# A change to a kernel

A Trainium2 kernel in raw Bass. Each change is traced through the code before it is run; then its result is given, and at the end why.

## The inputs

From the reference program:

~~~python
kernel_name = 'mk_cond_seq_d2_seqx_r4_63f1ce'
~~~

The reference program's inputs, by name, type and shape:

~~~text
x: float32 [64, 64, 256]
cond_256: float32 [64, 64]
L0_cond_attn_gamma_w: float32 [256, 64]
L0_cond_attn_beta_w: float32 [256, 64]
L0_cond_W_q: float32 [256, 256]
L0_cond_W_k: float32 [256, 256]
L0_cond_W_v: float32 [256, 256]
L0_cond_W_o: float32 [256, 256]
L0_cond_attn_alpha_w: float32 [256, 64]
L0_cond_ffn_gamma_w: float32 [256, 64]
L0_cond_ffn_beta_w: float32 [256, 64]
L0_cond_gate_w: float32 [1024, 256]
L0_cond_hidden_w: float32 [1024, 256]
L0_cond_out_w: float32 [256, 1024]
L0_cond_out_b: float32 [256]
L0_cond_ffn_alpha_w: float32 [256, 64]
L1_cond_weight: float32 [256]
L1_cond_bias: float32 [256]
L1_cond_lin_w: float32 [256, 64]
L1_cond_lin_b: float32 [256]
~~~

## The kernel

This version passes the check below. Parts that the changes do not touch are left out, as marked.

~~~python
from contextlib import ExitStack
import numpy as np
import concourse.bass as bass
from concourse import mybir
F32, F32R, BF16, I32 = mybir.dt.float32, mybir.dt.float32r, mybir.dt.bfloat16, mybir.dt.int32
ALU, ACT, AX = mybir.AluOpType, mybir.ActivationFunctionType, mybir.AxisListType
P = 128
B, L, D = 64, 64, 256
HEADS, DH = 16, 16
DT = 64
HID = 4 * D
KD = D // P
SEQ = 8
TOK = SEQ * L
GROUPS = B // SEQ
TT = TOK // P
G = 2
J = 4
CH = HID // P
SCALE = (HEADS / D) ** 0.5
EPS_RMS, EPS_LN = 1e-6, 1e-5
NEWTON = 3
LD_TABLE = 16 * 3
LD_SHIFT = 16 * 5
SETUP_TANH, SETUP_SHIFT = 1, 5
ZEROED = 3
RSQRT_MAGIC = float(0x5F3759DF)
TABLES = ("attn_gamma", "attn_beta", "attn_alpha", "ffn_gamma", "ffn_beta", "ffn_alpha")
GA, BA, AA, GF, BF, AF = range(6)
C_ID, C_PAR, C_NEG, C_BLK, C_ONE, C_ROW, C_SEL = 0, 128, 130, 134, 166, 198, 202
C_END = C_SEL + G * SEQ * 2
def shape_constants():
    c = np.zeros((P, C_END), np.float32)
    p = np.arange(P)
    c[p, C_ID + p] = 1
    c[p, C_PAR + (p // DH) % 2] = 1
    c[p, C_NEG + p % J] = -1
    for e in range(2):
        c[64 * e:64 * e + 64, C_BLK + DH * e:C_BLK + DH * e + DH] = 1
    c[:, C_ONE:C_ONE + 32] = 1
    for t in range(TT):
        c[32 * t, C_ROW + t] = 1
    for r in range(P):
        c[r, C_SEL + 2 * ((r % 64) // J) + r // 64] = 1
    return c
def build(nc, x, xT, condT, tabT, linT, linb, lnw, lnb, wqkT, wvT, woT, ghT, outT, outb_dram,
          consts, out):
    with ExitStack() as ctx:
        def sb(name, shape, dt=F32):
            return ctx.enter_context(nc.sbuf_tensor(name, shape, dt))
        def sem(name):
            return ctx.enter_context(nc.semaphore(name))
        cst = sb("cst", [P, C_END])
        sel = sb("sel", [P, G * SEQ, P], BF16)
        row = sb("row", [P, TT, P])
        identb = sb("identb", [P, 64], BF16)
        wqk = sb("wqk", [P, 2, KD, 2 * D], F32R)
        wv = sb("wv", [P, KD, D])
        wo = sb("wo", [P, 2, KD, D], F32R)
        gh = sb("gh", [P, 2, KD, 2 * HID], F32R)
        wout = sb("wout", [P, 2, CH, D], F32R)
        outb = sb("outb", [P, KD])
        tabs = sb("tabs", [P, len(TABLES), KD, B])
        w2 = sb("w2", [P, D])
        xtok = sb("xtok", [P, TT, D])
        xres = sb("xres", [P, KD, TOK])
        xn = sb("xn", [P, KD, TOK])
        xs = sb("xs", [P, 2, KD, TOK], F32R)
        qT = sb("qT", [P, G, TOK])
        kTb = sb("kTb", [P, G, TOK], BF16)
        qpar = sb("qpar", [P, G, SEQ, 2, L], BF16)
# ... lines 72 to 74 left out
        vblk = sb("vblk", [P, SEQ, G * J, 2, DH])
# ... lines 76 to 79 left out
        work_c = sb("work_c", [P, 2, TOK])
# ... lines 81 to 90 left out
        nt1 = sb("nt1", [P, 3, 2, TT])
        nt2 = sb("nt2", [P, 3, P])
        banks = ctx.enter_context(nc.psum_tensor("banks", [P, 8, 512], F32))
        shift_dram = nc.dram_tensor("shift_dram", [B, D], F32, kind="Internal").ap()
        ident = cst[:, C_ID:C_ID + P]
        setup_area = pt[0:DT].rearrange("p b j q -> p (b j q)")
        n_tab = len(TABLES) * D
        tabw = setup_area[:, 0:n_tab].rearrange("p (t n) -> p t n", n=D)
        linw = setup_area[:, n_tab:n_tab + D]
        cond = setup_area[:, n_tab + D:n_tab + D + B]
        lnw_b, lnb_b, linb_b = final[:, 0, :], final[:, 1, :], final[:, 2, :]
        cvec = final[:, 3, :]
        v_psum = banks[:, 6:8, :].rearrange("p k (b j d) -> p (k b) j d", b=4, d=DH)
        max_t = banks[:, 6, :].bitcast(BF16)[:, 0:L]
        ld_tables, ld_wv, ld_lin, ld_x, ld_res, ld_shift = map(
            sem, ("ld_tables", "ld_wv", "ld_lin", "ld_x", "ld_res", "ld_shift"))
        ld_stage = (sem("ld_stage0"), sem("ld_stage1"))
        kpair_moved, qpair_moved, out_stored, shift_stored = map(
            sem, ("kpair_moved", "qpair_moved", "out_stored", "shift_stored"))
        zeroed, selectors_ready = sem("zeroed"), sem("selectors_ready")
        tables_mm, shift_mm, tables_ready, identb_ready, setup_dve, setup_act = map(
            sem, ("tables_mm", "shift_mm", "tables_ready", "identb_ready", "setup_dve", "setup_act"))
        stage_hi, stage_lo = sem("stage_hi"), sem("stage_lo")
        k_mm, q_mm, v_mm, s_mm, mt_mm, st_mm, den_mm, o_mm, xt_mm, op_mm, ss_mm, rb_mm, gate_mm, hidden_mm, out_mm, ft_mm = map(
            sem, ("k_mm", "q_mm", "v_mm", "s_mm", "mt_mm", "st_mm", "den_mm", "o_mm", "xt_mm", "op_mm", "ss_mm",
                  "rb_mm", "gate_mm", "hidden_mm", "out_mm", "ft_mm"))
        k_ready, q_ready, v_ready, max_ready, negmax_ready, p_ready = map(
            sem, ("k_ready", "q_ready", "v_ready", "max_ready", "negmax_ready", "p_ready"))
        nt1_set, x_stats, norm1_steps, xs_scaled, xn_gamma, xn_beta, xs_hi, xs_lo = map(
            sem, ("nt1_set", "x_stats", "norm1_steps", "xs_scaled", "xn_gamma", "xn_beta", "xs_hi", "xs_lo"))
        o_steps, o_hi, o_lo, x2_steps, sq_ready, x2_gamma = map(
            sem, ("o_steps", "o_hi", "o_lo", "x2_steps", "sq_ready", "x2_gamma"))
        norm2_steps, x2n_steps, x2s_hi, x2s_lo = map(
            sem, ("norm2_steps", "x2n_steps", "x2s_hi", "x2s_lo"))
        tanh_ready, h_steps, h_hi, h_lo = map(sem, ("tanh_ready", "h_steps", "h_hi", "h_lo"))
        x2_kept, x3_steps, x3_tok, ln_stats, final_steps = map(
            sem, ("x2_kept", "x3_steps", "x3_tok", "ln_stats", "final_steps"))
        stage = (work_b, work_d)
        def ktiles(a):
            return a.rearrange("(k p) n -> p k n", p=P)
        chunks = [(ktiles(wqkT), wqk[:, 0], wqk[:, 1]), (ktiles(woT), wo[:, 0], wo[:, 1])]
        EARLY = len(chunks)
        for k in range(KD):
            for h in range(2):
                cols = slice(HID * h, HID * h + HID)
                chunks.append((ktiles(ghT)[:, k, cols], gh[:, 0, k, cols], gh[:, 1, k, cols]))
        for h in range(2):
# ... lines 138 to 144 left out
        def cut_in_slot(c):
            return range(EARLY + 2 * (c - 3), EARLY + 2 * (c - 2)) if 3 <= c <= 5 else ()
        def later(g):
            return not isinstance(g, int) or g > 0
        def table(t, g, m=None):
            if m is not None:
                return tabs[:, t, m, bass.ds(g * SEQ, SEQ)].unsqueeze(2).to_broadcast([P, SEQ, L])
            return tabs[:, t, :, bass.ds(g * SEQ, SEQ)].unsqueeze(3).to_broadcast([P, KD, SEQ, L])
        def by_seq(ap):
            return ap.rearrange("p k (b t) -> p k b t", b=SEQ)
        def by_token(ap):
            return ap.rearrange("p (b t) -> p b t", b=SEQ)
# ... lines 157 to 160 left out
        passes = [(k, a, b) for a, b in ((0, 0), (1, 0), (0, 1)) for k in range(KD)]
        RS = 1 + 3 * NEWTON
        N2 = 1 + RS
        XS, LS = 2 * TT + 2, 2 * TT + 1
# ... lines 165 to 167 left out
        def _(sp):
            def load_stage(n):
                if n >= 2:
                    sp.wait_ge(stage_hi, n - 1)
                    sp.wait_ge(stage_lo, n - 1)
                sp.dma_start(stage_view(n), chunks[n][0]).then_inc(ld_stage[n % 2], 16)
            def load_x(g):
                if later(g):
                    sp.wait_ge(xt_mm, g)
                sp.dma_start(xtok[:, :, :], x_v[g]).then_inc(ld_x, 16)
            def load_res(g):
                if later(g):
                    sp.wait_ge(x2_steps, 2 * g)
                sp.dma_start(xres[:, :, :], xT_v[g]).then_inc(ld_res, 16)
            def load_shift(f):
                if later(f):
                    sp.wait_ge(final_steps, FS * f)
                for b in range(2):
                    sp.dma_start(shift[64 * b:64 * b + 64, :, :],
                                 shift_v[f][b:b + 1].to_broadcast([L, TT, D])).then_inc(ld_shift, 16)
            def move_pairs(g):
                sp.wait_ge(k_ready, 3 * g + 1)
                for j in range(J):
                    r = slice(32 * j, 32 * j + 32)
                    sp.dma_start(kpair[r, :, j, :], kTb[r, :, :]).then_inc(kpair_moved, 16)
                sp.wait_ge(q_ready, 3 * g + 1)
                for j in range(J):
                    r = slice(32 * j, 32 * j + 32)
                    sp.dma_start(qpair[r, :, j, :], qT[r, :, :]).then_inc(qpair_moved, 16)
            def store(f):
                sp.wait_ge(final_steps, FS * f + FS)
                sp.dma_start(out_v[f], final[:, :, :]).then_inc(out_stored, 16)
            load_x(0)
            sp.dma_start(tabw, tabT).then_inc(ld_tables, 16)
            sp.dma_start(cond, condT).then_inc(ld_tables, 16)
            sp.dma_start(cst[:, :], consts).then_inc(ld_tables, 16)
            load_stage(0)
            sp.dma_start(wv[:, :, :], ktiles(wvT)).then_inc(ld_wv, 16)
            sp.dma_start(linw, linT).then_inc(ld_lin, 16)
            for dst, src in ((lnw_b, lnw), (lnb_b, lnb), (linb_b, linb)):
                sp.dma_start(dst, src.to_broadcast([P, D])).then_inc(ld_lin, 16)
            sp.dma_start(outb[:, :], outb_dram).then_inc(ld_lin, 16)
            for n in range(1, EARLY + 2):
                load_stage(n)
            sp.wait_ge(setup_dve, SETUP_SHIFT)
            sp.dma_start(shift_dram, cvec[0:B]).then_inc(shift_stored, 16)
            sp.wait_ge(zeroed, ZEROED)
            move_pairs(0)
            load_x(1)
# ... lines 217 to 222 left out
            move_pairs(1)
            def step(i, first=False):
                load_x(i + 1)
                load_res(i)
# ... lines 227 to 242 left out
                sp.wait_ge(final_steps, FS * (GROUPS - 1) + TT + TT // 2 * (h + 1))
                sp.dma_start(out_v[GROUPS - 1][:, tiles], final[:, tiles, :]).then_inc(out_stored, 16)
            sp.wait_ge(out_stored, 16 * (GROUPS + 1))
        @block.tensor
        def _(pe):
            mm = nc.tensor.matmul
            def setup_tables():
                pe.wait_ge(ld_tables, LD_TABLE)
                for t in range(len(TABLES)):
                    for k in range(KD):
                        c = (t * KD + k) * B
                        last = mm(banks[:, c // 512, c % 512:c % 512 + B], tabw[:, t, P * k:P * k + P], cond,
                                  start=True, stop=True)
                last.then_inc(tables_mm, 1)
            def setup_shift():
                pe.wait_ge(ld_lin, LD_SHIFT)
                mm(banks[0:B, 2, 0:D], cond, linw, start=True, stop=True).then_inc(shift_mm, 1)
            def transpose_x(g):
                pe.wait_ge(xs_scaled, g + 1)
                if later(g):
                    pe.wait_ge(p_ready, 4 * g)
                for k in range(KD):
                    for t in range(TT):
                        last = nc.tensor.transpose(banks[:, 4 + k, P * t:P * t + P],
                                                   xtok[:, t, P * k:P * k + P], ident)
                last.then_inc(xt_mm, 1)
            def project_qk(g, which, done):
                for m in range(G):
                    c = D * which + P * m
                    for n, (k, a, b) in enumerate(passes):
                        if b and m == 0:
                            pe.wait_ge(xs_lo, g + 1)
                        last = mm(banks[:, 4 + m, :], wqk[:, a, k, c:c + P], xs[:, b, k, :],
                                  start=(n == 0), stop=(n == 5))
                last.then_inc(done, 1)
            def k_proj(g):
                pe.wait_ge(xs_hi, g + 1)
                project_qk(g, 1, k_mm)
            def q_proj(g):
                pe.wait_ge(k_ready, 3 * g + 3)
                project_qk(g, 0, q_mm)
            def v_proj(g):
                if later(g):
                    pe.wait_ge(x2_steps, 2 * g)
                    pe.wait_ge(norm2_steps, N2 * (g - 1) + 1)
                for b in range(SEQ):
                    for k in range(KD):
                        for e in range(2):
                            wcols = wv[:, k, :].rearrange("p (j e d) -> p j e d", e=2, d=DH)[:, :, e, :]
                            last = mm(banks[64 * e:64 * e + 64, 6 + b // 4, P * (b % 4):P * (b % 4) + P],
                                      xn[:, k, L * b:L * b + L], wcols, start=(k == 0), stop=(k == KD - 1))
                last.then_inc(v_mm, 1)
            def scores_for_max(g, n):
                if n == 0:
                    pe.wait_ge(v_ready, 2 * g + 2)
                    pe.wait_ge(kpair_moved, 64 * g + 64)
                    pe.wait_ge(q_ready, 3 * g + 3)
                else:
                    pe.wait_ge(max_ready, 4 * g + n - 1)
                h, base = n // 2, 6 - 2 * (n % 2)
                for i in range(4):
                    b = 4 * (n % 2) + i
                    last = mm(banks[:, base + i // 2, 256 * (i % 2):256 * (i % 2) + 256], qpar[:, h, b],
                              kpair[:, h, :, L * b:L * b + L], start=True, stop=True)
                last.then_inc(s_mm, 1)
            def transpose_max(g):
                for e in range(2):
                    r = slice(64 * e, 64 * e + 64)
                    last = nc.tensor.transpose(max_t[r, :], smax[r, :], identb[r, :])
                last.then_inc(mt_mm, 1)
            def scores(g, n, alternate=False):
                h, base = n // 2, 2 if alternate and n % 2 else 4
                if n == 0:
                    pe.wait_ge(negmax_ready, g + 1)
                    pe.wait_ge(qpair_moved, 64 * g + 64)
                elif not alternate:
                    pe.wait_ge(p_ready, 4 * g + n)
                elif n >= 2:
                    pe.wait_ge(p_ready, 4 * g + n - 1)
                for i in range(4):
                    b = 4 * (n % 2) + i
                    dst = banks[:, base + i // 2, 256 * (i % 2):256 * (i % 2) + 256]
                    mm(dst, kpar[:, h, b], qpair[:, h, :, L * b:L * b + L], start=True, stop=False)
                    last = mm(dst, sel[:, SEQ * h + b], negmax[:, :, :], start=False, stop=True)
                last.then_inc(st_mm, 1)
            def attend(g, h):
                pe.wait_ge(p_ready, 4 * g + 2 * h + 2)
                if h:
                    pe.wait_ge(o_steps, 4 * g + 2)
                for j in range(J):
                    last = mm(banks[32 * j:32 * j + 32, 7, :], cst[:, C_BLK:C_BLK + 32], pt[:, :, j, :],
                              start=True, stop=True)
                last.then_inc(den_mm, 1)
                for b in range(SEQ):
                    for j in range(J):
                        last = mm(banks[32 * j:32 * j + 32, 6, L * b:L * b + L], vblk[:, b, J * h + j],
                                  pt[:, b, j, :], start=True, stop=True)
                last.then_inc(o_mm, 1)
            def o_proj(g):
                pe.wait_ge(o_hi, 2 * g + 2)
                pe.wait_ge(o_lo, 2 * g + 2)
                for m in range(KD):
                    for n, (k, a, b) in enumerate(passes):
                        last = mm(banks[:, 6 + m, :], wo[:, a, k, P * m:P * m + P], os_[:, b, k, :],
                                  start=(n == 0), stop=(n == 5))
                last.then_inc(op_mm, 1)
            def square_sums(g):
                pe.wait_ge(sq_ready, g + 1)
# ... lines 351 to 362 left out
            def gate_hidden(f, c, alternate=False):
                base, back = (2 + 2 * (c % 2), 2) if alternate else (2, 1)
                if c == 0:
                    pe.wait_ge(x2s_hi, KD * f + 1)
                    if later(f):
                        pe.wait_ge(x3_tok, f)
                elif c >= back:
                    pe.wait_ge(h_steps, 2 * CH * f + 2 * (c - back) + 1)
                steps = [(part, n) for part in range(2) for n in range(6)]
                if c == 0:
                    steps.sort(key=lambda step: step[1] >= 4)
                for part, n in steps:
                    k, a, b = passes[n]
                    if c >= back and part and n == 0:
                        pe.wait_ge(h_steps, 2 * CH * f + 2 * (c - back) + 2)
                    if c == 0 and part == 0 and n == 1:
                        pe.wait_ge(x2s_hi, KD * f + KD)
                    if c == 0 and part == 0 and n >= 4:
                        pe.wait_ge(x2s_lo, KD * f + k + 1)
                    w = HID * part + P * c
                    last = mm(banks[:, base + part, :], gh[:, a, k, w:w + P], x2s[:, b, k, :],
                              start=(n == 0), stop=(n == 5))
                    if n == 5:
                        last.then_inc((gate_mm, hidden_mm)[part], 1)
            def ffn_out(f, c):
                pe.wait_ge(h_hi, CH * f + c + 1)
                pe.wait_ge(h_lo, CH * f + c + 1)
                for m in range(KD):
                    for a, b in ((0, 0), (1, 0), (0, 1)):
                        last = mm(banks[:, m, :], wout[:, a, c, P * m:P * m + P], hs[:, c % 2, b, :],
                                  start=(c == 0 and a == b == 0), stop=(c == CH - 1 and b == 1))
                last.then_inc(out_mm, 1)
# ... lines 395 to 402 left out
            def head(g, norm2=True, ln=True):
                if ln:
                    square_sums(g - 1)
                k_proj(g)
                if ln:
                    ffn_out(g - 2, CH - 1)
                elif norm2:
                    square_sums(g - 1)
                v_proj(g)
                if norm2:
                    spread_rms(g - 1)
                if ln:
                    transpose_out(g - 2)
                q_proj(g)
            def main(g, fed=True, more=True):
                f = g - 1
                if fed:
                    gate_hidden(f, 0)
                scores_for_max(g, 0)
                scores_for_max(g, 1)
                if fed:
                    gate_hidden(f, 1)
                    ffn_out(f, 0)
                scores_for_max(g, 2)
                scores_for_max(g, 3)
                if fed:
                    gate_hidden(f, 2)
                pe.wait_ge(max_ready, 4 * g + 4)
                if fed:
                    ffn_out(f, 1)
                transpose_max(g)
                if fed:
                    gate_hidden(f, 3)
                    scores(g, 0)
                    ffn_out(f, 2)
                    gate_hidden(f, 4)
                    scores(g, 1)
                    ffn_out(f, 3)
                    attend(g, 0)
                    scores(g, 2)
                    gate_hidden(f, 5)
                    scores(g, 3)
                    ffn_out(f, 4)
                    attend(g, 1)
                    gate_hidden(f, 6)
                else:
                    for n in range(3):
                        scores(g, n, alternate=True)
                    attend(g, 0)
                    scores(g, 3, alternate=True)
                    attend(g, 1)
                if more:
                    transpose_x(g + 1)
                if fed:
                    ffn_out(f, 5)
                o_proj(g)
                if fed:
                    gate_hidden(f, 7)
                    ffn_out(f, 6)
            setup_tables()
            transpose_x(0)
            setup_shift()
            pe.wait_ge(ld_wv, 16)
            pe.wait_ge(stage_lo, 1)
            pe.wait_ge(stage_hi, 1)
            head(0, norm2=False, ln=False)
            pe.wait_ge(selectors_ready, 2)
            pe.wait_ge(identb_ready, 2)
            main(0, fed=False)
            head(1, ln=False)
            pe.wait_ge(stage_hi, len(chunks))
            pe.wait_ge(stage_lo, len(chunks))
            main(1)
            head(2)
# ... lines 477 to 493 left out
        def _(act):
            def cut_hi(n):
                act.wait_ge(ld_stage[n % 2], 16 * (n // 2 + 1))
                nc.scalar.activation(chunks[n][1], stage_view(n), ACT.Copy).then_inc(stage_hi, 1)
            def xs_split(g):
                act.wait_ge(xn_beta, g + 1)
                nc.scalar.activation(xs[:, 0], xn[:, :, :], ACT.Copy).then_inc(xs_hi, 1)
            def k_out(g):
                act.wait_ge(k_mm, g + 1)
                nc.scalar.activation(kTb[:, :, :], banks[:, 4:6, :], ACT.Copy).then_inc(k_ready, 1)
                for e in range(2):
                    nc.scalar.activation(kpar[:, :, :, e, :], by_seq(banks[:, 4:6, :]), ACT.Copy,
                                         scale=cst[:, C_PAR + e:C_PAR + e + 1]).then_inc(k_ready, 1)
            def v_out(g):
                act.wait_ge(v_mm, g + 1)
                for e in range(2):
                    r = slice(64 * e, 64 * e + 64)
                    nc.scalar.activation(vblk[r, :, :, e, :], v_psum[r], ACT.Copy).then_inc(v_ready, 1)
            def tanh(f, c, base=2):
                act.wait_ge(gate_mm, CH * f + c + 1)
                if c == 0 and later(f):
                    act.wait_ge(x3_steps, X3 * f)
                if c >= 2 or later(f):
                    act.wait_ge(h_lo, CH * f + c - 1)
                nc.scalar.activation(act_t[:, c % 2, :], banks[:, base, :], ACT.Tanh, scale=0.5)\
                    .then_inc(tanh_ready, 1)
            def hidden_hi(f, c):
                act.wait_ge(h_steps, 2 * CH * f + 2 * c + 2)
                if c >= 2 or later(f):
                    act.wait_ge(out_mm, CH * f + c - 1)
                nc.scalar.activation(hs[:, c % 2, 0, :], act_t[:, c % 2, :], ACT.Copy).then_inc(h_hi, 1)
            def exp(g, n, base=4):
                act.wait_ge(st_mm, 4 * g + n + 1)
                if n >= 2 or later(g):
                    act.wait_ge(o_mm, 2 * g + n // 2)
                b = 4 * (n % 2)
                nc.scalar.activation(pt[:, b:b + 4].rearrange("p b j q -> p (b j q)"),
                                     banks[:, base:base + 2, :].rearrange("p k n -> p (k n)"), ACT.Exp,
                                     scale=SCALE).then_inc(p_ready, 1)
            def o_split(g, h):
                act.wait_ge(o_steps, 4 * g + 2 * h + 2)
                nc.scalar.activation(os_[:, 0, h, :], work_c[:, 1, :], ACT.Copy).then_inc(o_hi, 1)
            def square(g):
                act.wait_ge(x2_steps, 2 * g + 2)
                act.wait_ge(o_lo, 2 * g + 2)
                nc.scalar.activation(work_c[:, :, :], x2[:, :, :], ACT.Square).then_inc(sq_ready, 1)
            def x2_split(g):
                for k in range(KD):
                    act.wait_ge(x2n_steps, 2 * KD * g + KD + k + 1)
                    nc.scalar.activation(x2s[:, 0, k], work_b[:, k, :], ACT.Copy).then_inc(x2s_hi, 1)
            def copy_x3(f):
                act.wait_ge(ft_mm, f + 1)
                if later(f):
                    act.wait_ge(out_stored, 16 * f)
                nc.scalar.activation(final[:, :, :].rearrange("p t n -> p (t n)"),
                                     banks[:, 2:4, :].rearrange("p k n -> p (k n)"), ACT.Copy)\
                    .then_inc(x3_tok, 1)
            def keep_x2(f):
                if later(f):
                    act.wait_ge(ft_mm, f)
                nc.scalar.activation(work_d[:, :, :], x2[:, :, :], ACT.Copy).then_inc(x2_kept, 1)
            def feed(f, c, base=2):
                tanh(f, c, base)
                hidden_hi(f, c)
            def head(g, norm2=True, ln=True):
                k_out(g)
                v_out(g)
                if ln:
                    copy_x3(g - 2)
                if norm2:
                    x2_split(g - 1)
                    keep_x2(g - 1)
            def main(g, fed=True, more=True):
                f = g - 1
                def fill(c):
                    if fed:
                        feed(f, c)
                    else:
                        for n in cut_in_slot(c):
                            cut_hi(n)
                for c in range(4):
                    fill(c)
                odd = 4 if fed else 2
                exp(g, 0)
                fill(4)
                exp(g, 1, odd)
                exp(g, 2)
                o_split(g, 0)
                fill(5)
                exp(g, 3, odd)
                o_split(g, 1)
                fill(6)
                if more:
                    xs_split(g + 1)
                if fed:
                    tanh(f, 7)
                square(g)
                if fed:
                    hidden_hi(f, 7)
            cut_hi(0)
            xs_split(0)
            cut_hi(1)
            act.wait_ge(setup_dve, SETUP_TANH)
            nc.scalar.activation(cvec[0:B], cvec[0:B], ACT.Tanh).then_inc(setup_act, 1)
            act.wait_ge(zeroed, 1)
            head(0, norm2=False, ln=False)
            main(0, fed=False)
            head(1, ln=False)
            act.wait_ge(shift_stored, 16)
            main(1)
            head(2)
# ... lines 605 to 614 left out
        def _(dve):
            V = nc.vector
            def rsqrt(steps, n, v, y, t):
# ... lines 618 to 620 left out
                for r in range(NEWTON):
                    V.tensor_tensor(t, y, y, ALU.mult).then_inc(steps, 1)
                    dve.wait_ge(steps, n + 3 * r + 2)
                    V.scalar_tensor_tensor(out=t, in0=t, scalar=-0.5, in1=v, op0=ALU.mult, op1=ALU.mult)\
                        .then_inc(steps, 1)
                    dve.wait_ge(steps, n + 3 * r + 3)
                    V.scalar_tensor_tensor(out=y, in0=t, scalar=1.5, in1=y, op0=ALU.add, op1=ALU.mult)\
                        .then_inc(steps, 1)
                    dve.wait_ge(steps, n + 3 * r + 4)
            def setup_tables():
                dve.wait_ge(ld_tables, LD_TABLE)
                for e in range(2):
                    V.tensor_copy(identb[64 * e:64 * e + 64, :], ident[64 * e:64 * e + 64, 64 * e:64 * e + 64])\
                        .then_inc(identb_ready, 1)
                dve.wait_ge(tables_mm, 1)
                n = len(TABLES) * KD * B
                V.tensor_copy(tabs[:, :, :, :].rearrange("p t k b -> p (t k b)"),
                              banks[:, 0:2, :].rearrange("p k n -> p (k n)")[:, 0:n]).then_inc(tables_ready, 1)
            def setup_shift():
                dve.wait_ge(ld_lin, LD_SHIFT)
                dve.wait_ge(shift_mm, 1)
                V.tensor_tensor(cvec[0:B], banks[0:B, 2, 0:D], linb_b[0:B], ALU.add).then_inc(setup_dve, 1)
                V.tensor_tensor(w2[:, :], lnw_b, lnw_b, ALU.mult).then_inc(setup_dve, 1)
                dve.wait_ge(setup_act, 1)
                V.tensor_tensor(cvec[0:B], cvec[0:B], lnb_b[0:B], ALU.add).then_inc(setup_dve, 1)
                dve.wait_ge(setup_dve, 3)
                V.tensor_tensor(cvec[0:B], cvec[0:B], lnw_b[0:B], ALU.mult).then_inc(setup_dve, 1)
                dve.wait_ge(setup_dve, 4)
                V.tensor_tensor(cvec[0:B], cvec[0:B], lnb_b[0:B], ALU.add).then_inc(setup_dve, 1)
            def cut_lo(n):
                dve.wait_ge(stage_hi, n + 1)
                V.tensor_tensor(chunks[n][2], stage_view(n), chunks[n][1].bitcast(F32), ALU.subtract)\
                    .then_inc(stage_lo, 1)
            def stats_x(g):
                dve.wait_ge(ld_x, 16 * g + 16)
                for t in range(TT):
                    V.bn_stats(stat[:, 0, t, :], xtok[:, t, :]).then_inc(x_stats, 1)
                dve.wait_ge(x_stats, XS * g + TT)
                V.memset(nt1[:, 2, 0, :], 0.0)
                for t in range(TT):
                    V.bn_aggr(mv[:, 0, t, :], stat[:, 0, t, :]).then_inc(x_stats, 1)
                dve.wait_ge(x_stats, XS * g + 2 * TT)
                V.tensor_tensor(nt1[:, 2, 0, :], mv[:, 0, :, 0], mv[:, 0, :, 0], ALU.mult).then_inc(x_stats, 1)
                dve.wait_ge(x_stats, XS * g + 2 * TT + 1)
                V.scalar_tensor_tensor(out=nt1[:, 0, 0, :], in0=nt1[:, 2, 0, :], scalar=EPS_RMS,
                                       in1=mv[:, 0, :, 1], op0=ALU.add, op1=ALU.add).then_inc(x_stats, 1)
            def stats_x3(f, tile=lambda t: final[:, t, :]):
                for t in range(TT):
# ... lines 669 to 673 left out
                dve.wait_ge(ln_stats, LS * f + 2 * TT)
                V.tensor_scalar(nt1[:, 0, 1, :], mv[:, 1, :, 1], EPS_LN, None, ALU.add).then_inc(ln_stats, 1)
            def rsqrt_both(n):
                v, y, t = (nt1[:, i].rearrange("p a t -> p (a t)") for i in range(3))
                rsqrt(norm1_steps, RS * n, v, y, t)
            def scale_xn(g):
                dve.wait_ge(xt_mm, g + 1)
                V.tensor_tensor(by_seq(xn[:, :, :]), by_seq(banks[:, 4:6, :]), table(GA, g), ALU.mult)\
                    .then_inc(xn_gamma, 1)
            def q_out(g):
                dve.wait_ge(q_mm, g + 1)
                V.tensor_copy(qT[:, :, :], banks[:, 4:6, :]).then_inc(q_ready, 1)
                dve.wait_ge(q_ready, 3 * g + 1)
                for e in range(2):
                    V.tensor_scalar(qpar[:, :, :, e, :], by_seq(qT[:, :, :]),
                                    cst[:, C_PAR + e:C_PAR + e + 1], None, ALU.mult).then_inc(q_ready, 1)
            def max_over_keys(g, n):
                dve.wait_ge(s_mm, 4 * g + n + 1)
                base = 6 - 2 * (n % 2)
                V.tensor_reduce(smax[:, 16 * n:16 * n + 16],
                                banks[:, base:base + 2, :].rearrange("p k (r c) -> p (k r) c", c=L),
                                AX.X, ALU.max).then_inc(max_ready, 1)
            def negate_max(g):
                dve.wait_ge(mt_mm, g + 1)
                V.tensor_tensor(negmax[:, :, :], max_t.unsqueeze(1).to_broadcast([P, J, L]),
                                cst[:, C_NEG:C_NEG + J].unsqueeze(2).to_broadcast([P, J, L]), ALU.mult)\
                    .then_inc(negmax_ready, 1)
            def normalise(g, h):
                dve.wait_ge(den_mm, 2 * g + h + 1)
                V.reciprocal(work_c[:, 0, :], banks[:, 7, :]).then_inc(o_steps, 1)
                dve.wait_ge(o_steps, 4 * g + 2 * h + 1)
                dve.wait_ge(o_mm, 2 * g + h + 1)
                if h:
                    dve.wait_ge(o_hi, 2 * g + 1)
                    dve.wait_ge(o_lo, 2 * g + 1)
                V.tensor_tensor(work_c[:, 1, :], banks[:, 6, :], work_c[:, 0, :], ALU.mult).then_inc(o_steps, 1)
            def residual1(g):
                dve.wait_ge(op_mm, g + 1)
                dve.wait_ge(ld_res, 16 * g + 16)
                V.tensor_tensor(by_seq(work_b[:, :, :]), by_seq(banks[:, 6:8, :]), table(AA, g), ALU.mult)\
                    .then_inc(x2_steps, 1)
                dve.wait_ge(x2_steps, 2 * g + 1)
                V.tensor_tensor(x2[:, :, :], work_b[:, :, :], xres[:, :, :], ALU.add).then_inc(x2_steps, 1)
            def norm2(g):
                v, y, t = (nt2[:, i, :] for i in range(3))
                dve.wait_ge(ss_mm, g + 1)
                V.tensor_scalar(v, banks[:, 7, 0:P], 1.0 / D, EPS_RMS, ALU.mult, ALU.add).then_inc(norm2_steps, 1)
                dve.wait_ge(norm2_steps, N2 * g + 1)
                rsqrt(norm2_steps, N2 * g + 1, v, y, t)
# ... lines 723 to 761 left out
            def head(g, norm2_=True, ln=True):
                if norm2_:
                    norm2(g - 1)
                if ln:
                    residual2(g - 2)
                if norm2_:
                    scale_x2(g - 1)
                q_out(g)
            def main(g, fed=True, more=True, ln=True):
                f = g - 1
                def fill(c):
                    if fed:
                        feed(f, c)
                    else:
                        for n in cut_in_slot(c):
                            cut_lo(n)
                fill(0)
                max_over_keys(g, 0)
                max_over_keys(g, 1)
                fill(1)
                max_over_keys(g, 2)
                max_over_keys(g, 3)
                fill(2)
                negate_max(g)
                if more:
                    stats_x(g + 1)
                fill(3)
                if ln:
                    dve.wait_ge(x3_tok, g - 1)
                    stats_x3(g - 2)
                if more:
                    dve.wait_ge(x_stats, XS * (g + 2))
                if ln:
                    dve.wait_ge(ln_stats, LS * (g - 1))
                rsqrt_both(g + 1)
                fill(4)
                if ln:
                    finish(g - 2)
                normalise(g, 0)
                fill(5)
                normalise(g, 1)
                fill(6)
                if more:
                    scale_xn(g + 1)
                residual1(g)
                fill(7)
            V.memset(nt1[:, :, :, :], 1.0).then_inc(nt1_set, 1)
            dve.wait_ge(nt1_set, 1)
            stats_x(0)
            dve.wait_ge(x_stats, XS)
            rsqrt_both(0)
            setup_tables()
            dve.wait_ge(tables_ready, 1)
            scale_xn(0)
            cut_lo(0)
            cut_lo(1)
            setup_shift()
            head(0, norm2_=False, ln=False)
            main(0, fed=False, ln=False)
            head(1, ln=False)
            main(1, ln=False)
            head(2)
            with dve.Fori(2, GROUPS - 1) as i:
# ... lines 825 to 840 left out
            def in_banks(t):
                return banks[:, 2 + t // 2, 256 * (t % 2):256 * (t % 2) + D]
# ... lines 843 to 849 left out
        def _(pool):
            tt = nc.gpsimd.tensor_tensor
            def scale_x(g):
                pool.wait_ge(norm1_steps, RS * g + RS)
                tt(xtok[:, :, :], xtok[:, :, :], nt1[:, 1, 0, :].unsqueeze(2).to_broadcast([P, TT, D]),
                   ALU.mult).then_inc(xs_scaled, 1)
            def shift_xn(g):
                pool.wait_ge(xn_gamma, g + 1)
                tt(by_seq(xn[:, :, :]), by_seq(xn[:, :, :]), table(BA, g), ALU.add).then_inc(xn_beta, 1)
            def xs_split(g):
                pool.wait_ge(xs_hi, g + 1)
                tt(xs[:, 1], xn[:, :, :], xs[:, 0].bitcast(F32), ALU.subtract).then_inc(xs_lo, 1)
            def o_split(g, h):
                pool.wait_ge(o_hi, 2 * g + h + 1)
                tt(os_[:, 1, h, :], work_c[:, 1, :], os_[:, 0, h, :].bitcast(F32), ALU.subtract).then_inc(o_lo, 1)
            def x2_by_gamma(g):
                pool.wait_ge(x2_steps, 2 * g + 2)
                tt(by_seq(work_b[:, :, :]), by_seq(x2[:, :, :]), table(GF, g), ALU.mult).then_inc(x2_gamma, 1)
            def x2_split(g):
                for k in range(KD):
                    pool.wait_ge(x2s_hi, KD * g + k + 1)
                    tt(x2s[:, 1, k], work_b[:, k, :], x2s[:, 0, k].bitcast(F32), ALU.subtract).then_inc(x2s_lo, 1)
            def hidden_lo(f, c):
                pool.wait_ge(h_hi, CH * f + c + 1)
                tt(hs[:, c % 2, 1, :], act_t[:, c % 2, :], hs[:, c % 2, 0, :].bitcast(F32), ALU.subtract)\
                    .then_inc(h_lo, 1)
            def main(g, fed=True, more=True):
                f = g - 1
                def fill(c):
                    if fed:
                        hidden_lo(f, c)
                for c in range(5):
                    fill(c)
                    if more and c == 3:
                        scale_x(g + 1)
                o_split(g, 0)
                fill(5)
                o_split(g, 1)
                fill(6)
                if more:
                    shift_xn(g + 1)
                    xs_split(g + 1)
                x2_by_gamma(g)
                fill(7)
            nc.gpsimd.memset(vblk[:, :, :, :, :], 0.0).then_inc(zeroed, 1)
            nc.gpsimd.memset(kpair[:, :, :, :], 0.0).then_inc(zeroed, 1)
            scale_x(0)
            pool.wait_ge(tables_ready, 1)
            shift_xn(0)
            xs_split(0)
            nc.gpsimd.memset(qpair[:, :, :, :], 0.0).then_inc(zeroed, 1)
            nc.gpsimd.tensor_copy(sel[:, :, :].rearrange("p c (e k) -> p (c e) k", e=2),
                                  cst[:, C_SEL:C_SEL + 2 * G * SEQ].unsqueeze(2).to_broadcast([P, 2 * G * SEQ, L]))\
                .then_inc(selectors_ready, 1)
            nc.gpsimd.tensor_copy(row[:, :, :], cst[:, C_ROW:C_ROW + TT].unsqueeze(2).to_broadcast([P, TT, P]))\
# ... lines 905 to 916 left out
def kernel(x, cond_256, L1_cond_weight, L1_cond_bias, L1_cond_lin_w, L1_cond_lin_b, **w):
    import concourse.bacc as bacc
    from concourse.bass_utils import run_bass_kernel_spmd
    def layer0(name):
        return np.asarray(w["L0_cond_" + name])
# ... lines 922 to 931 left out
        wqkT=np.concatenate([layer0("W_q").T, layer0("W_k").T], axis=1),
        wvT=layer0("W_v").T,
        woT=layer0("W_o").T,
# ... lines 935 to 941 left out
    args = [nc.dram_tensor(k, a.shape, mybir.dt.from_np(a.dtype), kind="ExternalInput").ap()
            for k, a in arrays.items()]
    args.append(nc.dram_tensor("y", (B, L, D), F32, kind="ExternalOutput").ap())
# ... lines 945 to 948 left out
~~~

## The check

Each version is built for the chip and then run in the instruction-level simulator with its race detector on. The run must end, and the outputs must be finite and agree with the reference within bounds. A version can fail by a data race, a semaphore race, a deadlock, NaN or inf, wrong values, a read of memory that it has not written, or a refusal by the build. The simulator fills memory that was never written with NaN and refuses most reads of bytes that still belong to an earlier tile.

## Change 1, to the kernel above

~~~diff
--- before.py
+++ after.py
@@ -27,6 +27,7 @@
 RSQRT_MAGIC = float(0x5F3759DF)
 TABLES = ("attn_gamma", "attn_beta", "attn_alpha", "ffn_gamma", "ffn_beta", "ffn_alpha")
 GA, BA, AA, GF, BF, AF = range(6)
+FIRST_TABLES, OTHER_TABLES = (GA, BA), (AA, GF, BF, AF)
 C_ID, C_PAR, C_NEG, C_BLK, C_ONE, C_ROW, C_SEL = 0, 128, 130, 134, 166, 198, 202
 C_END = C_SEL + G * SEQ * 2
 def shape_constants():
@@ -55,7 +56,7 @@
         row = sb("row", [P, TT, P])
         identb = sb("identb", [P, 64], BF16)
         wqk = sb("wqk", [P, 2, KD, 2 * D], F32R)
-        wv = sb("wv", [P, KD, D])
+        wv = sb("wv", [P, 2, KD, D], F32R)
         wo = sb("wo", [P, 2, KD, D], F32R)
         gh = sb("gh", [P, 2, KD, 2 * HID], F32R)
         wout = sb("wout", [P, 2, CH, D], F32R)
@@ -100,10 +101,10 @@
         cond = setup_area[:, n_tab + D:n_tab + D + B]
         lnw_b, lnb_b, linb_b = final[:, 0, :], final[:, 1, :], final[:, 2, :]
         cvec = final[:, 3, :]
-        v_psum = banks[:, 6:8, :].rearrange("p k (b j d) -> p (k b) j d", b=4, d=DH)
+        v_kept, v_swapped = (a[:, :, :].rearrange("p k n -> p (k n)") for a in (xn, work_c))
         max_t = banks[:, 6, :].bitcast(BF16)[:, 0:L]
-        ld_tables, ld_wv, ld_lin, ld_x, ld_res, ld_shift = map(
-            sem, ("ld_tables", "ld_wv", "ld_lin", "ld_x", "ld_res", "ld_shift"))
+        ld_tables, ld_lin, ld_x, ld_res, ld_shift = map(
+            sem, ("ld_tables", "ld_lin", "ld_x", "ld_res", "ld_shift"))
         ld_stage = (sem("ld_stage0"), sem("ld_stage1"))
         kpair_moved, qpair_moved, out_stored, shift_stored = map(
             sem, ("kpair_moved", "qpair_moved", "out_stored", "shift_stored"))
@@ -114,8 +115,8 @@
         k_mm, q_mm, v_mm, s_mm, mt_mm, st_mm, den_mm, o_mm, xt_mm, op_mm, ss_mm, rb_mm, gate_mm, hidden_mm, out_mm, ft_mm = map(
             sem, ("k_mm", "q_mm", "v_mm", "s_mm", "mt_mm", "st_mm", "den_mm", "o_mm", "xt_mm", "op_mm", "ss_mm",
                   "rb_mm", "gate_mm", "hidden_mm", "out_mm", "ft_mm"))
-        k_ready, q_ready, v_ready, max_ready, negmax_ready, p_ready = map(
-            sem, ("k_ready", "q_ready", "v_ready", "max_ready", "negmax_ready", "p_ready"))
+        k_ready, q_ready, v_out, v_moved, v_ready, max_ready, negmax_ready, p_ready = map(
+            sem, ("k_ready", "q_ready", "v_out", "v_moved", "v_ready", "max_ready", "negmax_ready", "p_ready"))
         nt1_set, x_stats, norm1_steps, xs_scaled, xn_gamma, xn_beta, xs_hi, xs_lo = map(
             sem, ("nt1_set", "x_stats", "norm1_steps", "xs_scaled", "xn_gamma", "xn_beta", "xs_hi", "xs_lo"))
         o_steps, o_hi, o_lo, x2_steps, sq_ready, x2_gamma = map(
@@ -128,7 +129,7 @@
         stage = (work_b, work_d)
         def ktiles(a):
             return a.rearrange("(k p) n -> p k n", p=P)
-        chunks = [(ktiles(wqkT), wqk[:, 0], wqk[:, 1]), (ktiles(woT), wo[:, 0], wo[:, 1])]
+        chunks = [(ktiles(w), parts[:, 0], parts[:, 1]) for w, parts in ((wqkT, wqk), (wvT, wv), (woT, wo))]
         EARLY = len(chunks)
         for k in range(KD):
             for h in range(2):
@@ -190,7 +191,13 @@
                 for j in range(J):
                     r = slice(32 * j, 32 * j + 32)
                     sp.dma_start(kpair[r, :, j, :], kTb[r, :, :]).then_inc(kpair_moved, 16)
-                sp.wait_ge(q_ready, 3 * g + 1)
+                sp.wait_ge(v_out, g + 1)
+                if later(g):
+                    sp.wait_ge(ss_mm, g)
+                for e in range(2):
+                    sp.dma_start(v_swapped[64 * e:64 * e + 64], v_kept[64 - 64 * e:128 - 64 * e])\
+                        .then_inc(v_moved, 16)
+                sp.wait_ge(q_ready, 6 * g + 2)
                 for j in range(J):
                     r = slice(32 * j, 32 * j + 32)
                     sp.dma_start(qpair[r, :, j, :], qT[r, :, :]).then_inc(qpair_moved, 16)
@@ -202,12 +209,12 @@
             sp.dma_start(cond, condT).then_inc(ld_tables, 16)
             sp.dma_start(cst[:, :], consts).then_inc(ld_tables, 16)
             load_stage(0)
-            sp.dma_start(wv[:, :, :], ktiles(wvT)).then_inc(ld_wv, 16)
+            load_stage(1)
             sp.dma_start(linw, linT).then_inc(ld_lin, 16)
             for dst, src in ((lnw_b, lnw), (lnb_b, lnb), (linb_b, linb)):
                 sp.dma_start(dst, src.to_broadcast([P, D])).then_inc(ld_lin, 16)
             sp.dma_start(outb[:, :], outb_dram).then_inc(ld_lin, 16)
-            for n in range(1, EARLY + 2):
+            for n in range(2, EARLY + 2):
                 load_stage(n)
             sp.wait_ge(setup_dve, SETUP_SHIFT)
             sp.dma_start(shift_dram, cvec[0:B]).then_inc(shift_stored, 16)
@@ -246,9 +253,9 @@
         @block.tensor
         def _(pe):
             mm = nc.tensor.matmul
-            def setup_tables():
+            def setup_tables(names):
                 pe.wait_ge(ld_tables, LD_TABLE)
-                for t in range(len(TABLES)):
+                for t in names:
                     for k in range(KD):
                         c = (t * KD + k) * B
                         last = mm(banks[:, c // 512, c % 512:c % 512 + B], tabw[:, t, P * k:P * k + P], cond,
@@ -285,20 +292,20 @@
                 if later(g):
                     pe.wait_ge(x2_steps, 2 * g)
                     pe.wait_ge(norm2_steps, N2 * (g - 1) + 1)
-                for b in range(SEQ):
-                    for k in range(KD):
-                        for e in range(2):
-                            wcols = wv[:, k, :].rearrange("p (j e d) -> p j e d", e=2, d=DH)[:, :, e, :]
-                            last = mm(banks[64 * e:64 * e + 64, 6 + b // 4, P * (b % 4):P * (b % 4) + P],
-                                      xn[:, k, L * b:L * b + L], wcols, start=(k == 0), stop=(k == KD - 1))
+                for t in range(TT):
+                    for n, (k, a, b) in enumerate(passes):
+                        last = mm(banks[:, 6 + t // 2, D * (t % 2):D * (t % 2) + D],
+                                  xs[:, a, k, P * t:P * t + P], wv[:, b, k, :], start=(n == 0), stop=(n == 5))
                 last.then_inc(v_mm, 1)
             def scores_for_max(g, n):
                 if n == 0:
-                    pe.wait_ge(v_ready, 2 * g + 2)
+                    pe.wait_ge(v_out, g + 1)
                     pe.wait_ge(kpair_moved, 64 * g + 64)
-                    pe.wait_ge(q_ready, 3 * g + 3)
+                    pe.wait_ge(q_ready, 6 * g + 4)
                 else:
                     pe.wait_ge(max_ready, 4 * g + n - 1)
+                if n == 2:
+                    pe.wait_ge(q_ready, 6 * g + 6)
                 h, base = n // 2, 6 - 2 * (n % 2)
                 for i in range(4):
                     b = 4 * (n % 2) + i
@@ -329,6 +336,8 @@
                 pe.wait_ge(p_ready, 4 * g + 2 * h + 2)
                 if h:
                     pe.wait_ge(o_steps, 4 * g + 2)
+                else:
+                    pe.wait_ge(v_ready, 4 * g + 4)
                 for j in range(J):
                     last = mm(banks[32 * j:32 * j + 32, 7, :], cst[:, C_BLK:C_BLK + 32], pt[:, :, j, :],
                               start=True, stop=True)
@@ -459,12 +468,12 @@
                 if fed:
                     gate_hidden(f, 7)
                     ffn_out(f, 6)
-            setup_tables()
+            setup_tables(FIRST_TABLES)
             transpose_x(0)
+            setup_tables(OTHER_TABLES)
             setup_shift()
-            pe.wait_ge(ld_wv, 16)
-            pe.wait_ge(stage_lo, 1)
-            pe.wait_ge(stage_hi, 1)
+            pe.wait_ge(stage_lo, 2)
+            pe.wait_ge(stage_hi, 2)
             head(0, norm2=False, ln=False)
             pe.wait_ge(selectors_ready, 2)
             pe.wait_ge(identb_ready, 2)
@@ -504,11 +513,23 @@
                 for e in range(2):
                     nc.scalar.activation(kpar[:, :, :, e, :], by_seq(banks[:, 4:6, :]), ACT.Copy,
                                          scale=cst[:, C_PAR + e:C_PAR + e + 1]).then_inc(k_ready, 1)
-            def v_out(g):
+            def keep_v(g):
                 act.wait_ge(v_mm, g + 1)
+                nc.scalar.activation(v_kept, banks[:, 6:8, :].rearrange("p k n -> p (k n)"), ACT.Copy)\
+                    .then_inc(v_out, 1)
+            def place_v(g, src, same):
+                by_tile = vblk[:, :, :, :, :].rearrange("p (t s) j e d -> p t s j e d", s=2)
+                v = src.rearrange("p (t j e d) -> p t j e d", t=TT, e=2, d=DH)
                 for e in range(2):
                     r = slice(64 * e, 64 * e + 64)
-                    nc.scalar.activation(vblk[r, :, :, e, :], v_psum[r], ACT.Copy).then_inc(v_ready, 1)
+                    nc.scalar.activation(by_tile[r, :, e if same else 1 - e, :, e, :], v[r, :, :, e, :], ACT.Copy)\
+                        .then_inc(v_ready, 1)
+            def place_v_kept(g):
+                act.wait_ge(v_out, g + 1)
+                place_v(g, v_kept, True)
+            def place_v_swapped(g):
+                act.wait_ge(v_moved, 32 * g + 32)
+                place_v(g, v_swapped, False)
             def tanh(f, c, base=2):
                 act.wait_ge(gate_mm, CH * f + c + 1)
                 if c == 0 and later(f):
@@ -557,11 +578,14 @@
                 hidden_hi(f, c)
             def head(g, norm2=True, ln=True):
                 k_out(g)
-                v_out(g)
+                keep_v(g)
+                place_v_kept(g)
                 if ln:
                     copy_x3(g - 2)
                 if norm2:
                     x2_split(g - 1)
+                place_v_swapped(g)
+                if norm2:
                     keep_x2(g - 1)
             def main(g, fed=True, more=True):
                 f = g - 1
@@ -578,9 +602,12 @@
                 fill(4)
                 exp(g, 1, odd)
                 exp(g, 2)
+                if not fed:
+                    exp(g, 3, odd)
                 o_split(g, 0)
                 fill(5)
-                exp(g, 3, odd)
+                if fed:
+                    exp(g, 3, odd)
                 o_split(g, 1)
                 fill(6)
                 if more:
@@ -591,8 +618,9 @@
                 if fed:
                     hidden_hi(f, 7)
             cut_hi(0)
+            cut_hi(1)
             xs_split(0)
-            cut_hi(1)
+            cut_hi(2)
             act.wait_ge(setup_dve, SETUP_TANH)
             nc.scalar.activation(cvec[0:B], cvec[0:B], ACT.Tanh).then_inc(setup_act, 1)
             act.wait_ge(zeroed, 1)
@@ -627,15 +655,16 @@
                     V.scalar_tensor_tensor(out=y, in0=t, scalar=1.5, in1=y, op0=ALU.add, op1=ALU.mult)\
                         .then_inc(steps, 1)
                     dve.wait_ge(steps, n + 3 * r + 4)
-            def setup_tables():
+            def setup_identity():
                 dve.wait_ge(ld_tables, LD_TABLE)
                 for e in range(2):
                     V.tensor_copy(identb[64 * e:64 * e + 64, :], ident[64 * e:64 * e + 64, 64 * e:64 * e + 64])\
                         .then_inc(identb_ready, 1)
-                dve.wait_ge(tables_mm, 1)
-                n = len(TABLES) * KD * B
-                V.tensor_copy(tabs[:, :, :, :].rearrange("p t k b -> p (t k b)"),
-                              banks[:, 0:2, :].rearrange("p k n -> p (k n)")[:, 0:n]).then_inc(tables_ready, 1)
+            def setup_tables(names, n):
+                dve.wait_ge(tables_mm, n)
+                cols = slice(names[0] * KD * B, (names[-1] + 1) * KD * B)
+                V.tensor_copy(tabs[:, :, :, :].rearrange("p t k b -> p (t k b)")[:, cols],
+                              banks[:, 0:2, :].rearrange("p k n -> p (k n)")[:, cols]).then_inc(tables_ready, 1)
             def setup_shift():
                 dve.wait_ge(ld_lin, LD_SHIFT)
                 dve.wait_ge(shift_mm, 1)
@@ -682,11 +711,13 @@
                     .then_inc(xn_gamma, 1)
             def q_out(g):
                 dve.wait_ge(q_mm, g + 1)
-                V.tensor_copy(qT[:, :, :], banks[:, 4:6, :]).then_inc(q_ready, 1)
-                dve.wait_ge(q_ready, 3 * g + 1)
-                for e in range(2):
-                    V.tensor_scalar(qpar[:, :, :, e, :], by_seq(qT[:, :, :]),
-                                    cst[:, C_PAR + e:C_PAR + e + 1], None, ALU.mult).then_inc(q_ready, 1)
+                for h in range(G):
+                    V.tensor_copy(qT[:, h, :], banks[:, 4 + h, :]).then_inc(q_ready, 1)
+                for h in range(G):
+                    dve.wait_ge(q_ready, 6 * g + h + 1)
+                    for e in range(2):
+                        V.tensor_scalar(qpar[:, h, :, e, :], by_token(qT[:, h, :]),
+                                        cst[:, C_PAR + e:C_PAR + e + 1], None, ALU.mult).then_inc(q_ready, 1)
             def max_over_keys(g, n):
                 dve.wait_ge(s_mm, 4 * g + n + 1)
                 base = 6 - 2 * (n % 2)
@@ -700,6 +731,8 @@
                     .then_inc(negmax_ready, 1)
             def normalise(g, h):
                 dve.wait_ge(den_mm, 2 * g + h + 1)
+                if h == 0:
+                    dve.wait_ge(v_ready, 4 * g + 4)
                 V.reciprocal(work_c[:, 0, :], banks[:, 7, :]).then_inc(o_steps, 1)
                 dve.wait_ge(o_steps, 4 * g + 2 * h + 1)
                 dve.wait_ge(o_mm, 2 * g + h + 1)
@@ -810,11 +843,19 @@
             stats_x(0)
             dve.wait_ge(x_stats, XS)
             rsqrt_both(0)
-            setup_tables()
+            dve.wait_ge(norm1_steps, RS)
+            V.tensor_tensor(xtok[:, :, :], xtok[:, :, :], nt1[:, 1, 0, :].unsqueeze(2).to_broadcast([P, TT, D]),
+                            ALU.mult).then_inc(xs_scaled, 1)
+            setup_tables(FIRST_TABLES, 1)
             dve.wait_ge(tables_ready, 1)
+            cut_lo(0)
             scale_xn(0)
-            cut_lo(0)
+            dve.wait_ge(xn_gamma, 1)
+            V.tensor_tensor(by_seq(xn[:, :, :]), by_seq(xn[:, :, :]), table(BA, 0), ALU.add).then_inc(xn_beta, 1)
             cut_lo(1)
+            setup_tables(OTHER_TABLES, 2)
+            cut_lo(2)
+            setup_identity()
             setup_shift()
             head(0, norm2_=False, ln=False)
             main(0, fed=False, ln=False)
@@ -878,6 +919,8 @@
                 def fill(c):
                     if fed:
                         hidden_lo(f, c)
+                if not later(g):
+                    pool.wait_ge(tables_ready, 2)
                 for c in range(5):
                     fill(c)
                     if more and c == 3:
@@ -893,9 +936,6 @@
                 fill(7)
             nc.gpsimd.memset(vblk[:, :, :, :, :], 0.0).then_inc(zeroed, 1)
             nc.gpsimd.memset(kpair[:, :, :, :], 0.0).then_inc(zeroed, 1)
-            scale_x(0)
-            pool.wait_ge(tables_ready, 1)
-            shift_xn(0)
             xs_split(0)
             nc.gpsimd.memset(qpair[:, :, :, :], 0.0).then_inc(zeroed, 1)
             nc.gpsimd.tensor_copy(sel[:, :, :].rearrange("p c (e k) -> p (c e) k", e=2),
~~~

### Trace

1. Hunks in order.
 - Constants: `FIRST_TABLES`, `OTHER_TABLES`.
 - `wv` becomes a split F32R buffer; `v_kept` aliases `xn` and `v_swapped` aliases `work_c`; `v_psum` and `ld_wv` go.
 - Semaphores `v_out`, `v_moved` are new; `chunks` gains wv, so `EARLY` is 3.
 - SP: `move_pairs` gains two partition-swap DMAs; its q wait becomes `6 * g + 2`; `load_stage(1)` moves forward.
 - PE: `setup_tables(names)` is called twice around `transpose_x(0)`; `v_proj` uses `xs` and `wv` in six passes into banks 6 and 7; waits in `scores_for_max` and `attend` change.
 - ACT: `keep_v`, `place_v_kept`, `place_v_swapped`; `exp(g, 3)` is earlier when not fed; setup gains `cut_hi(2)`.
 - DVE: table copy in two parts (bank 0, bank 1), `q_out` per half, a wait in `normalise`, and the first scale and beta steps taken from Pool.
 - Pool: those steps removed; `tables_ready` 2 awaited in the first `main`.

2. Space and staging. `wv` adds 2 KiB per partition; sizes inferred for the buffers, with the small ones, stay below about 208 KiB. Chunks: 3 early plus, by the old slots 2..7, six more, total 9. `cut_in_slot` gives 3,4 then 5,6 then 7,8. Chunk 1 uses `work_d`, chunk 8 `work_b`. Before `residual1(0)` overwrites `work_b`, DVE has queued `cut_lo(8)` in `fill(5)`, which waited `stage_hi` 9. `stage_view` is left out, as are the SP lines that load chunks 5 to 8.

3. Does the setup deadlock? SP issues loads 0 and 1 unguarded, then `ld_lin`, then load 2 on `stage_hi` 1 and `stage_lo` 1. DVE scales x (`xs_scaled` 1), copies the first tables, runs `cut_lo(0)`, `scale_xn(0)`, beta, `cut_lo(1)`. ACT runs `cut_hi(0)`, `cut_hi(1)`, `xs_split(0)` on `xn_beta` 1, `cut_hi(2)`. None of these waits on a later item of its own queue; load 4 needs `stage_lo` 3, which `cut_lo(2)` gives before `setup_shift`. No cycle.

4. Can moved increments mix on `xs_scaled` and `xn_beta`? Pool's first `scale_x(1)` needs `norm1_steps` 2·RS, behind `ld_x` 32, behind `xt_mm` 1, which itself needed `xs_scaled` 1. For `xn_beta`, Pool needs `xn_gamma` 2, after group 0's main. One increment is settled before the next is possible.

5. V arithmetic. Tile t=0 goes to bank 6 columns 0–255, t=1 to 256–511, t=3 to bank 7 columns 256–511. Each tile ends its six passes before the next `start=True`; finished data survives a clearing of bits. `xs[:, a]` with `wv[:, b]` gives hi·hi, lo·hi, hi·lo. Row p of tile t is sequence 2t + p//64. `place_v(..., True)` puts half e at s=e; after the swap DMA half e holds sequence 1-e, matching `1 - e`. Column split `(t j e d)` is 4·8·2·16 = 1024.

6. Lifetime of the aliases. `keep_v` overwrites `xn` after `v_mm`; Pool's last `xn` read gives `xs_lo`, which PE waited in `k_proj`. Next `xn` write, `scale_xn(g+1)`, follows `normalise(g, 0)` with `dve.wait_ge(v_ready, 4 * g + 4)`; that count includes the swapped half, hence `v_moved`, hence the DMA read. For `work_c`, the swap DMA waits `ss_mm` g, after PE read the previous squares; reciprocal overwrites it only after `v_ready`. With two 16s per group, `v_moved` 32 at g=0 and 64 at g=1 means full completion.

7. Q counts. Copies give 1 and 2, half 0 gives 3 and 4, half 1 gives 5 and 6. SP waits 2, scores n=0 waits 4, n=2 waits 6. Score n=1 overwrites banks 4 and 5 after both copies. `by_token(qT[:, h, :])` is [P, 8, 64], equal to the output.

8. Reordered ACT. For g=0, `exp(0,3)` needs `st_mm` 4 and `o_mm` 1. `attend(0,0)` needs `p_ready` 2 and `v_ready` 4, and score 3 needs `p_ready` 2 when `alternate` holds. ACT finished the placements in `head`. `place_v_swapped` precedes `keep_x2`, and needs only SP's move. That part of `step` is left out; no cycle shows.

9. Table reads. Does DVE's `residual1(0)` see AA? It waits `op_mm` 1, PE waited `o_lo` 2, and Pool reached that after `pool.wait_ge(tables_ready, 2)`. That closes the RAW.

10. PSUM bank of the split tables. `c = (t * KD + k) * B`: t=0,1 give 0..255, all bank 0; t=2,3 give 256..511, bank 0 again; t=4,5 give 512..767, bank 1. DVE's first copy reads `banks[:, 0:2, :]` flattened with `cols` 0..255, all 128 partitions of bank 0, after `tables_mm` 1. PE then runs `transpose_x(0)` (banks 4, 5) and `setup_tables(OTHER_TABLES)`, whose first matmul writes bank 0 at column 256.

11. What orders that write after the DVE read? PE's waits between are `xs_scaled` 1 and, again, `ld_tables`. DVE increments `xs_scaled` before it issues the copy: `ALU.mult).then_inc(xs_scaled, 1)` then `setup_tables(FIRST_TABLES, 1)`. The copy's own signal `tables_ready` is awaited by DVE and Pool, never PE. Nothing orders the pair. In the old code all table matmuls preceded one copy that waited for all of them, so this exposure is new.

12. Is disjointness of bytes a defence? Columns differ, so values are intact byte-wise. But the Trainium skill's PSUM page says two engines in the same bank and quadrant collide even at disjoint columns, and its rule is to guard by bank and quadrant, not by address. Likely timing favours the copy: about (120+256)/0.96 ≈ 390 ns against eight fp32 transposes before PE returns to bank 0. Timing is not an order, though, and a detector that follows waits would find none; one that looks only at overlap in time might stay silent.

13. The second copy waits `tables_mm` 2 and so follows every table write. `setup_shift` uses bank 2 alone.

14. Weighing: staging, V placement, aliases and counts close. The one open place is bank 0: PE's second table group against DVE's first table copy, met early in setup. The forecast is a data race by PSUM bank, with doubt left because bytes are disjoint and timing separates the two.

Verdict before the run: it fails with a data race (chance of passing: 42 in 100).

### Result

The version failed with a data race.

~~~text
PsumBankConflict: PSUM bank conflict (core 0): PE WRITE(banks) and the earlier DVE READ(banks) both use PSUM bank 0, partitions 0-31, and nothing orders them: the earlier instruction is DVE instruction #24 and engine PE is only synchronized with DVE instructions through #23.
Prior Instruction I-2542 : DVE TensorCopy wait:S[tables_mm]>=1 out=[dt.float32@tabs_set:[[768, 128], [1, 256]]] in=[dt.float32@banks_set:[[4096, 128], [1, 256]]]  update:S[tables_ready]++1
Current Instruction I-246 :  PE Matmult wait:S[ld_tables]>=48 out=[dt.float32@banks_set+256:[[4096, 128], [1, 64]]] in=[dt.float32@pt_set+1792:[[2048, 64], [1, 64]], dt.float32@pt_set+512:[[2048, 64], [1, 128]]] start_tensor_calc=True stop_tensor_calc=True tile_size=(64, 128) tile_position=(0, 0) 
~~~

## Trying a fix

Steps 10 and 11 found it: I-246, the matmul at `banks_set+256`, awaits only `ld_tables` 48, while DVE #24 (I-2542) reads bank 0; PE's `xs_scaled` wait covers DVE only through #23. PE must await I-2542's own `tables_ready` 1 before `OTHER_TABLES`.

~~~diff
--- before.py
+++ after.py
@@ -471,4 +471,5 @@
             setup_tables(FIRST_TABLES)
             transpose_x(0)
+            pe.wait_ge(tables_ready, 1)
             setup_tables(OTHER_TABLES)
             setup_shift()
~~~

The wait puts every matmul of the second group after the first copy's completion. DVE's copy needs only `tables_mm` 1, which PE gives before `transpose_x(0)`, so no cycle arises. The second `tables_ready` increment follows the first on DVE, behind `tables_mm` 2. Later bank reuse, alias lifetimes and Q counts close on a recount. The remaining risk is a fault hidden by this early stop, chiefly in the left-out SP lines. Chance of passing: 85 in 100.

The patched version passed the check.

The run confirms that the `tables_ready` wait cures the fault; it tests the rest of the change only in this check, and the patched version was not run on a chip. The cause's "must await" that count is too strong: `setup_tables(OTHER_TABLES)` moved below `pe.wait_ge(stage_lo, 2)` would also follow the copy, since DVE queues `cut_lo(1)` after it. Given up is the overlap of the second table group with the first copy.

## Why change 1 failed

The rule is the one in the check's message and on the Trainium skill's PSUM page: a TensorE write and a VectorE read of one bank and quadrant need an order even at disjoint columns. The passing kernel was protected because one copy followed all its table matmuls. A chip would be harmed if the two overlap in time; whether they would was not run.

The trace in hindsight. Steps 10 and 11 decided it, and they hold.

Step 1 is false where it says "DVE table copy in two parts (bank 0, bank 1)": the second copy takes columns 256 to 767, which is half of bank 0 and half of bank 1. Step 10 set this right. Step 4 is false where it puts `xn_gamma` 2 "after group 0's main": `scale_xn(g + 1)` gives it inside DVE's `main(0)`, and the step's conclusion stands.

Step 12's doubt, that a detector "might stay silent", is settled: the message objects that "nothing orders them", whether or not the two share bytes or time. Its words "values are intact byte-wise" are false for an overlap on a chip: by the same page a colliding read mostly returns wrong data even at disjoint columns, so the copied tables could be wrong. Its estimate that timing favours the copy was not run.

Step 2 rested on left-out lines for the use of `work_b` and `work_d` by chunk and inferred the space total; step 8 rested partly on `step`. The patched version's pass shows no fault there.

To carry over. When one PSUM evacuation is split so that matmuls resume between its parts, recount which bank and quadrants each part occupies. Where a resumed matmul writes a bank and quadrant that a copy reads, check that PE waits on the copy itself or on something ordered after it, not on an earlier DVE increment; a matmul into another bank, as in `transpose_x(0)`, needs no such wait. Disjoint columns of one bank do not suffice.
